# A change to a kernel

A Trainium2 kernel in raw Bass. Each change is traced through the code before it is run; then its result is given, and at the end why.

## The inputs

From the reference program:

~~~python
kernel_name = 'mk_xattn_ffn_d2_seqx_r8_7acc7f'
~~~

The reference program's inputs, by name, type and shape:

~~~text
x: float32 [8, 256, 128]
ctx_1024: float32 [8, 256, 128]
mask_Bx16xS2_ik1: int32 [8, 16, 256]
L0_xattn_Wq: float32 [128, 128]
L0_xattn_bq: float32 [128]
L0_xattn_Wk: float32 [128, 128]
L0_xattn_bk: float32 [128]
L0_xattn_Wv: float32 [128, 128]
L0_xattn_bv: float32 [128]
L0_ffn_W_router: float32 [128, 8]
L0_ffn_b_router: float32 [8]
L0_ffn_W1: float32 [8, 128, 512]
L0_ffn_b1: float32 [8, 512]
L0_ffn_W2: float32 [8, 512, 128]
L0_ffn_b2: float32 [8, 128]
L1_xattn_w_q: float32 [1024, 128]
L1_xattn_w_k: float32 [1024, 128]
L1_xattn_w_v: float32 [1024, 128]
L1_xattn_w_o: float32 [128, 1024]
L1_ffn_W_gate: float32 [128, 8]
L1_ffn_Wg: float32 [8, 128, 352]
L1_ffn_Wu: float32 [8, 128, 352]
L1_ffn_Wd: float32 [8, 352, 128]
~~~

## The kernel

This version passes the check below. Parts that the changes do not touch are left out, as marked.

~~~python
from contextlib import ExitStack
import numpy as np
import concourse.bass as bass
import concourse.mybir as mybir
from concourse.alu_op_type import AluOpType as ALU
F32, F32R, BF16 = mybir.dt.float32, mybir.dt.float32r, mybir.dt.bfloat16
I32, U32 = mybir.dt.int32, mybir.dt.uint32
ACT = mybir.ActivationFunctionType
AX = mybir.AxisListType.X
P = 128
B, S, D, H = 8, 256, 128, 16
QT = S // P
# ... lines 13 to 19 left out
E, TOPK = 8, 2
F0, F1 = 512, 352
C0 = F0 // P
C1 = -(-F1 // P)
# ... lines 24 to 73 left out
def program(nc, a, out):
    xs = [nc.dram_tensor(f"dispatch{n}", (ROWS, PAY), F32, kind="Internal").ap() for n in range(2)]
    yc = [nc.dram_tensor(f"results{n}", (TOPK * T, D), F32, kind="Internal").ap() for n in range(2)]
    with ExitStack() as ctx:
# ... lines 78 to 92 left out
        stage = sb("stage", [P, 2, 1024])
        w_up = sb("w_up", [P, E * 2 * 2 * F1], F32R)
# ... lines 95 to 131 left out
        before = sb("before", [1, NTILE])
# ... lines 133 to 141 left out
        nb1 = sb("nb1", [P, 2, 2, 2])
        rs1 = sb("rs1", [P, 2, 2, 2])
        rc1 = sb("rc1", [P, 2, 2, 2])
        def cst(name):
            return cf[:, slice(*_c[name])]
        def cstb(name):
            return cb[:, slice(*_b[name])]
        ident = cst("ident")
        maskraw = work[0:H, 8192:8192 + T].bitcast(I32).rearrange("h (b s) -> h b s", b=B)
        dest = cst("dest").rearrange("p (t c) -> p t c", c=TOPK)
        maskb = work[0:H, 13312:14336].bitcast(BF16).rearrange("h (b s) -> h b s", b=B)
        b2_bc = work[:, 12288:13312]
        mx0 = work[:, 14336:14848].rearrange("p (g t n) -> p g t n", g=2, t=QT)
        scratch = ybuf[0:1, :, :, :, :].rearrange("p r c t d -> p (r c t d)")
        lots = scratch[:, 0:E * T // P].rearrange("p (e n) -> p e n", e=E)
        past = scratch[:, 256:256 + NTILE * E].rearrange("p (n e) -> p n e", e=E)
        pastn = scratch[:, 640:640 + NTILE * E].rearrange("p (n e) -> p n e", e=E)
        wqk = ra[:, 0:2048].rearrange("p (w l n) -> p w l n", w=2, l=2)
        qb = ra[:, 2048:4096].rearrange("p (r g n) -> p r g n", r=2, g=G)
        kb = ra[:, 4096:6144].rearrange("p (r g n) -> p r g n", r=2, g=G)
        v0 = work[:, 0:2048].rearrange("p (r t h n) -> p r t h n", r=2, t=QT, h=H)
        pt0 = work[:, 2048:6144].rearrange("p (h n) -> p h n", h=8)
        ot0 = work[:, 6144:8192].rearrange("p (r g n) -> p r g n", r=2, g=G)
        w1p = ra[:, :].rearrange("p (w l n) -> p w l n", w=3, l=2)
        qt1 = work[:, 0:4096].rearrange("p (r m n) -> p r m n", r=2, m=M1)
        kt1 = work[:, 4096:8192].rearrange("p (r m n) -> p r m n", r=2, m=M1)
        v1 = work[:, 8192:12288].rearrange("p (r t n) -> p r t n", r=2, t=QT)
        p1 = work[:, 12288:13824].rearrange("p (r h n) -> p r h n", r=2, h=2)
        pt1 = work[:, 13824:15360].rearrange("p (r h n) -> p r h n", r=2, h=2)
        ot1 = work[:, 15360:17408].rearrange("p (m n) -> p m n", m=M1)
        xt = work[:, 0:4 * PAY].rearrange("p (r n) -> p r n", r=4)
        he = work[:, 1024:2048].rearrange("p (r n) -> p r n", r=2)
        ht = work[:, 2048:3072].rearrange("p (r n) -> p r n", r=2)
        hb = work[:, 3072:4096].rearrange("p (r n) -> p r n", r=2)
        ye = work[:, 4096:4096 + 4 * D].rearrange("p (r n) -> p r n", r=4)
        sg = work[:, 5120:5120 + 2 * F1].rearrange("p (r n) -> p r n", r=2)
        yfin = work[:, 8192:12288].rearrange("p (c t d) -> p c t d", c=TOPK, t=TT)
        once = """consts_in bias_in xa_in xb_in wv_in wr_in wo_in b1_in b2_in mask_in
# ... lines 180 to 186 stand in the diff
                     pay_ready=B, pay_dest=2 * B, pay_copy=B, t2_psum=B, t2_evac=B, lg_psum=B, lg_done=B, top_done=5 * B,
                     hot_done=B, hotb_done=B, diff_done=B, exp_done=B, wts_den=B, wts_one=B, wts_done=B, pfx_psum=B,
                     pos_done=B, slot_chain=3 * B, slot_ready=B, sent0=256, sent1=256, table=19, table_ready=1, ends_ready=1,
                     e_x=NTILE, e_xhi=NTILE, e_xlo=NTILE, e_h=NTILE, e_hs=0, e_hcopy=NTILE, e_ht=NTILE,
                     e_htev=NTILE, e_y=NTILE, e_yev=NTILE, e_dst=NTILE, comb_one=B, comb=B, y_in0=128, y_in1=128)
        for k in range(4):
            twice.update({f"xe_in{k}": 4 * NTILE, f"es_out{k}": 4 * NTILE})
        s = {n: ctx.enter_context(nc.semaphore(n)) for n in [*once, *twice]}
        def after(l, name, count):
            return s[name], count + l * twice[name]
        block = ctx.enter_context(nc.Block())
        def settle(eng):
            eng.sem_inc(s[{nc.sync: "passed_sp", nc.vector: "passed_ve"}.get(eng, "passed_po")], 1)
        def no(b):
            return 2 * b[0] + b[1]
        def par(b):
            return b[1] % 2
        def half(b):
            return b[0] + b[1] // 2
        def off(b, d):
            return (b[0], b[1] + d)
        def tno(t):
            return 4 * t[0] + t[1]
        def tq(t):
            return t[0] + t[1] // 4
# ... lines 212 to 222 stand in the diff
            if not (isinstance(count, int) and count <= 0):
                eng.wait_ge(sem, count)
        def batches(eng, body):
            body((0, -1))
            body((0, 0))
            with eng.Fori(0, 2) as i:
                body((i, 1))
                body((i, 2))
            for k in (5, 6, 7, 8):
                body((0, k))
        def steps(eng, step, begin=lambda i: None):
            table = begin(0)
            for k in range(4):
                step((0, k), k, table)
            with eng.Fori(1, NTILE // 4) as i:
                table = begin(i)
                for k in range(4):
                    step((i, k), 4, table)
            table = begin(NTILE // 4)
            for k in range(3):
                step((0, NTILE + k), NTILE + k, table)
        def experts_of(eng, l, i):
            return eng.value_load(tile_e[0:1, l, bass.ds(i, 1)], min_val=0, max_val=8 ** 6 - 1)
        def expert(table, t, d):
            return (table >> (3 * (t[1] % 4 - d + 3))) & 7
        def live(known, d):
            return known - d >= 0 and (known < NTILE or known - d < NTILE)
        @block.sync
        def _(sp):
            sp.dma_start(cf[:, :], a["cf"]).then_inc(s["consts_in"], 16)
            sp.dma_start(x_sb[:, 0:4, :], a["x"][0:4 * P, :].rearrange("(t p) d -> p t d", p=P)).then_inc(s["xa_in"], 16)
            sp.dma_start(ct[:, 0, :], a["ctxT"][:, 0:S]).then_inc(s["ctx_in0"], 16)
            sp.dma_start(cbi[:, :], a["cb"]).then_inc(s["cb_ready"], 16)
            sp.dma_start(wv0[:, :], a["wv0"]).then_inc(s["wv_in"], 16)
            sp.dma_start(ct[:, 1, :], a["ctxT"][:, S:2 * S]).then_inc(s["ctx_in1"], 16)
            sp.dma_start(bv_bc[:, :], a["bv"].to_broadcast([P, D])).then_inc(s["wv_in"], 16)
            sp.dma_start(x_sb[:, 4:TT, :], a["x"][4 * P:T, :].rearrange("(t p) d -> p t d", p=P)).then_inc(s["xb_in"], 16)
            sp.dma_start(wr[:, 0, :], a["wr0"]).then_inc(s["wr_in"], 16)
# ... lines 261 to 275 left out
            with sp.Fori(0, 3) as i:
                for k in (2, 3):
                    context(0, (i, k))
            def tiles(l):
# ... lines 280 to 290 left out
                with sp.Fori(1, NTILE // 4) as i:
# ... lines 292 to 310 left out
            with sp.Fori(0, 3) as i:
# ... lines 312 to 323 left out
        def _(pe):
# ... lines 325 to 425 left out
            def body0(b):
                c, c2, d = off(b, 1), off(b, 2), off(b, -1)
# ... lines 428 to 441 left out
                        if ahead(b, 0):
                            pe.wait_ge(s["qm_ready"], 2 * no(b) + 2)
                        else:
                            pe.wait_ge(*after(0, "pos_done", no(d)))
                        untranspose0(d, 0)
                    if n == 3 and ahead(b, -1):
                        untranspose0(d, 1)
                    if n == 4 and ahead(b, 1):
                        values0(c)
                    if n == 6 and ahead(b, 2):
                        need(pe, s["qm_ready"], 2 * no(b) + 2)
                        need(pe, s["o_mul"], 2 * no(d) + 2)
                        need(pe, *after(0, "x_split", no(c) + 1))
                        transpose_x(0, c2, None)
                    if n == 8 and ahead(b, 1):
                        if ahead(b, 2):
                            pe.wait_ge(*after(0, "x_split", no(c2) + 1))
                        else:
                            pe.wait_ge(s["o_mul"], 2 * no(d) + 2)
                        transpose_max(c, 0)
                    if n in (5, 9, 13) and ahead(b, 0):
                        mix0(b, n // 4 - 1)
                    if n in (9, 11) and ahead(b, 2):
                        project0(c2, (n - 9) // 2)
                    if n == 10 and ahead(b, -1):
                        transpose_t2(0, d, (s["qm_ready"], 2 * no(c) + 1) if ahead(b, 1) else (s["o_mul"], 2 * no(d) + 2))
                    if n == 11 and ahead(b, -1):
                        logits(0, d, None)
                    if n == 14 and ahead(b, -1):
                        prefix(0, d, None)
            transpose_x(0, (0, 0), None)
            pe.wait_ge(s["cb_ready"], 16)
            pe.wait_ge(s["wqk_split"], 1)
            pe.wait_ge(s["mask_ready"], 1)
            pe.wait_ge(s["wv_in"], 32)
            pe.wait_ge(s["wr_in"], 48)
            project0((0, 0), 0)
            project0((0, 0), 1)
# ... lines 480 to 486 stand in the diff
                    pe.wait_ge(s["he_pad"], 1)
                cc, ff = (C1, F1) if l else (C0, F0)
                def step(t, known, table):
                    e_up = expert(table, t, 1) if live(known, 1) else None
                    e_dn = expert(table, t, 3) if live(known, 3) else None
                    if live(known, 0):
                        pe.wait_ge(*after(l, f"xe_in{t[1] % 4}", 16 * (tq(t) + 1)))
                        if known:
                            pe.wait_ge(*after(l, "e_xlo", tno(t)))
                        pe.transpose(ps[:, 0, 0:P], xt[:, t[1] % 4, 0:D], ident).then_inc(s["e_x"], 1)
                    if live(known, 1):
                        u = off(t, -1)
                        pe.wait_ge(*after(l, "e_xlo", tno(u) + 1))
                        if known > 2:
                            pe.wait_ge(*after(l, "e_hcopy", tno(u) - 1))
                        for half_ in range(2 if l else 1):
                            bk = 1 + 2 * par(u) + half_ if l else 1 + par(u)
                            for n, (i, j) in enumerate(((0, 0), (1, 0), (0, 1))):
                                w = w_up[:, bass.ds(e_up * (ff * (4 if l else 2)) + (2 * half_ + j) * ff, ff)]
                                mm = pe.matmul(ps[:, bk, 0:ff], ex[:, par(u), i, :], w, start=(n == 0), stop=(n == 2))
                        mm.then_inc(s["e_h"], 1)
                    if live(known, 2):
                        u = off(t, -2)
                        pe.wait_ge(*after(l, "e_hcopy", tno(u) + 1))
                        if known > 3:
                            pe.wait_ge(*after(l, "e_htev", tno(u) - 1))
                        for k in range(cc):
                            tr = pe.transpose(ps[:, 5 + par(u), k * P:(k + 1) * P], he[:, par(u), k * P:(k + 1) * P], ident)
                        tr.then_inc(s["e_ht"], 1)
                    if live(known, 3):
                        u = off(t, -3)
                        pe.wait_ge(*after(l, "e_htev", tno(u) + 1))
                        if known > 3:
                            pe.wait_ge(*after(l, "e_yev", tno(u)))
                        for k in range(cc):
                            mm = pe.matmul(ps[:, 7, 0:D], ht[:, par(u), k * P:(k + 1) * P],
                                           w_dn[:, bass.ds(e_dn * (cc * D) + k * D, D)], start=(k == 0), stop=(k == cc - 1))
                        mm.then_inc(s["e_y"], 1)
# ... lines 525 to 548 left out
            def scores1(b, pp, first):
                if pp == 0:
                    pe.wait_ge(*after(1, "qk_ready", 8 * no(b) + 8))
                if not (first and pp < 2):
                    pe.wait_ge(s["s_exp"], 8 * no(b) + pp - 1)
# ... lines 554 to 563 left out
                mm.then_inc(s["s_psum"], 1)
            def turn1(b, pp, first):
                n = 8 * no(b) + pp
                pe.wait_ge(s["s_norm"], n + 1)
                if not (first and pp == 0):
                    pe.wait_ge(s["pt_evac"], n)
# ... lines 570 to 572 left out
                tr.then_inc(s["pt_psum"], 1)
            def mix1(b, pp, first):
                n = 8 * no(b) + pp
                pe.wait_ge(s["pt_evac"], n + 1)
                if pp == 0:
                    pe.wait_ge(s["v1_evac"], 4 * no(b) + 4)
# ... lines 579 to 589 left out
            def output1(b, free):
# ... lines 591 to 596 left out
                mm.then_inc(s["op_psum"], 1)
            pe.wait_ge(s["wl_split"], 3)
# ... lines 599 to 602 left out
            def vv(c, n):
                return (s["v1_evac"], 4 * no(c) + n)
# ... lines 605 to 612 left out
            def body1(b, ahead, behind):
                first = no(b) == 0 if isinstance(b[0], int) else False
                c, d = off(b, 1), off(b, -1)
# ... lines 616 to 669 left out
        def _(act):
            act.dma_start(stage[:, 0, :], a["wqk"]).then_inc(s["wqk_in"], 16)
# ... lines 672 to 674 left out
            def x_high(l, c):
                act.wait_ge(*after(l, "xt_psum", no(c) + 1))
                act.activation(hl[:, par(c), 0, 0, :], m[:, 0:S], ACT.Copy).then_inc(s["x_hi"], 1)
# ... lines 678 to 691 left out
            def take_out0(b, hf):
                act.wait_ge(*after(0, "pv_psum", 4 * no(b) + 2 * hf + 2))
                act.activation(ot0[:, par(b), 2 * hf:2 * hf + 2, :], ps[:, 6, :].rearrange("p (g n) -> p g n", g=2),
                               ACT.Copy).then_inc(s["pv_evac"], 1)
            def t2_out(l, b):
                act.wait_ge(*after(l, "t2_psum", no(b) + 1))
                act.activation(xnt[:, :], m[:, 0:S], ACT.Copy).then_inc(s["t2_evac"], 1)
# ... lines 699 to 702 left out
            act.activation(wqk[:, :, 0, :], stage[:, 0, :].rearrange("p (w n) -> p w n", w=2), ACT.Copy).then_inc(s["wqk_hi"], 1)
            act.wait_ge(s["mask_in"], 16)
            act.activation(maskb[:, :, :], maskraw, ACT.Copy).then_inc(s["mask_ready"], 1)
            act.wait_ge(s["consts_in"], 16)
            act.wait_ge(s["bias_ready"], 2)
            def body0(b):
                c, c2, d = off(b, 1), off(b, 2), off(b, -1)
# ... lines 710 to 720 left out
                    if n in (9, 11) and ahead(b, 2):
                        low_base(c2, (n - 9) // 2)
                    if n == 10 and ahead(b, -1):
                        t2_out(0, d)
                    if n == 15 and ahead(b, -1):
                        weight_exp(0, d)
            x_high(0, (0, 0))
            low_base((0, 0), 0)
            low_base((0, 0), 1)
            batches(act, body0)
            def experts(l):
                def step(t, known, table):
                    if live(known, 0):
                        act.wait_ge(*after(l, "e_x", tno(t) + 1))
                        if known > 1:
                            act.wait_ge(*after(l, "e_h", tno(t) - 1))
                        act.activation(ex[:, par(t), 0, :], ps[:, 0, 0:P], ACT.Copy).then_inc(s["e_xhi"], 1)
                    if live(known, 1):
                        u = off(t, -1)
                        act.wait_ge(*after(l, "e_h", tno(u) + 1))
                        if l == 0:
                            if known > 2:
                                act.wait_ge(*after(l, "e_ht", tno(u) - 1))
                            act.activation(he[:, par(u), :], ps[:, 1 + par(u), :], ACT.Copy).then_inc(s["e_hcopy"], 1)
                        else:
                            if known > 2:
                                act.wait_ge(*after(l, "e_hcopy", tno(u) - 1))
                            act.activation(sg[:, par(u), :], ps[:, 1 + 2 * par(u), 0:F1], ACT.Silu).then_inc(s["e_hs"], 1)
                steps(act, step)
            for w in range(3):
                act.wait_ge(s[f"st_in{w % 2}"], 16 * (E // 2 + 1 + w // 2))
                act.activation(w1p[:, w, 0, :], stage[:, w % 2, :], ACT.Copy).then_inc(s["wl_hi"], 1)
            experts(0)
            def qk_out(c, u, bank=7):
                act.wait_ge(*after(1, "qk_psum", 8 * no(c) + u + 1))
                dst = (kt1 if u // 4 else qt1)[:, par(c), 2 * (u % 4):2 * (u % 4) + 2, :]
                act.activation(dst, ps[:, bank, :].rearrange("p (k n) -> p k n", k=2), ACT.Copy).then_inc(s["qk_ready"], 1)
            def v_out(c, n, bank=7):
# ... lines 759 to 764 stand in the diff
                if not (first and pp < 2):
                    act.wait_ge(s["pt_psum"], n - 1)
                    act.wait_ge(s["s_rec"], n - 1)
                for e in range(2):
                    bk = ps[:, 2 * (pp % 2) + e, :]
                    for t, cols in ((0, slice(0, P)), (1, slice(P, 3 * P))):
                        ac = act.activation(p1[:, pp % 2, e, cols], bk[:, cols], ACT.Exp, scale=SC1,
                                            bias=nb1[:, pp % 2, e, t:t + 1], accum_out=rs1[:, pp % 2, e, t:t + 1])
                ac.then_inc(s["s_exp"], 1)
            def take_out1(b, k, first=False):
                act.wait_ge(*after(1, "pv_psum", 8 * no(b) + 2 * k + 2))
                if k == 0 and not first:
                    act.wait_ge(s["op_psum"], no(b))
                act.activation(ot1[:, 2 * k:2 * k + 2, :], ps[:, 6, :].rearrange("p (k n) -> p k n", k=2),
                               ACT.Copy).then_inc(s["pv_evac"], 1)
            def prologue1():
                c = (0, 0)
                x_high(1, c)
                for u in range(8):
                    qk_out(c, u, u)
                for n in range(4):
                    v_out(c, n, 4 + n)
            def body1(b, ahead, behind):
                first = no(b) == 0 if isinstance(b[0], int) else False
                c, d = off(b, 1), off(b, -1)
                for p in range(M1):
                    if ahead:
                        if p == 0:
                            x_high(1, c)
                        elif p in (1, 2, 3, 4):
# ... lines 795 to 800 stand in the diff
                    if p in (4, 6):
                        take_out1(b, p // 2 - 2, first)
                    if ahead and p in (0, 1, 2, 4):
# ... lines 804 to 813 stand in the diff
                t2_out(1, b)
                weight_exp(1, b)
            pipeline(act, prologue1, body1, epilogue1)
            experts(1)
            for q in range(4):
                act.wait_ge(s["fin_sum"], q + 1)
                dst = out[q * T // 4:(q + 1) * T // 4, :].rearrange("(t p) d -> p t d", p=P)
                act.dma_start(dst, x_sb[:, q * TT // 4:(q + 1) * TT // 4, :]).then_inc(s["out_done"], 16)
            act.wait_ge(s["out_done"], 64)
        @block.vector
        def _(ve):
            m = ps[:, 7, :]
            def stats(l, c, z, parts=(0, 1)):
                if 0 in parts:
                    settle(ve)
                    for t in range(QT):
                        ve.bn_stats(bn6[:, z, t, :], tokens(c, t)).then_inc(s[f"ln_stats{z}"], 1)
                if 1 in parts:
                    ve.wait_ge(*after(l, f"ln_stats{z}", 4 * no(c) + 2))
                    settle(ve)
                    for t in range(QT):
                        ve.bn_aggr(mv[:, z, t, :], bn6[:, z, t, :]).then_inc(s[f"ln_stats{z}"], 1)
            def normalise(l, c, z, dst, ready):
                ve.wait_ge(*after(l, f"rs_ready{z}", no(c) + 1))
                for t in range(QT):
                    op = ve.tensor_scalar(dst(t), tokens(c, t), mv[:, z, t, 0:1], rstd[:, z, t:t + 1], ALU.subtract, ALU.mult)
                op.then_inc(s[ready], 1)
                ve.wait_ge(*after(l, ready, no(c) + 1))
            def tokens(b, t):
                return x_sb[:, bass.ds(QT * no(b) + t, 1), :].rearrange("p a d -> p (a d)")
            def norm_in(l, c, used=True):
                if used:
                    ve.wait_ge(*after(l, "xt_psum", no(c) - 1))
                normalise(l, c, 0, lambda t: xn[:, par(c), t, :], "xn_ready")
            def norm_out(l, b, used):
                if used:
                    ve.wait_ge(*after(l, f"sent{par(b)}", 16 * QT * TOPK * half(b)))
                normalise(l, b, 1, lambda t: pay[:, par(b), t, 0, 0:D], "pay_ready")
            def x_low(l, c):
                ve.wait_ge(*after(l, "x_hi", no(c) + 1))
                ve.tensor_tensor(hl[:, par(c), 0, 1, :], m[:, 0:S], hl[:, par(c), 0, 0, :], ALU.subtract).then_inc(s["x_split"], 1)
            def qk0(c, u):
                w, gp = 1 - u % 2, u // 2
                ve.wait_ge(s["qk_chi"], 4 * no(c) + u + 1)
                for gi in range(2):
                    g = 2 * gp + gi
                    op = ve.scalar_tensor_tensor(out=(kb if w else qb)[:, par(c), g, :], in0=ps[:, BANK0[u], gi * S:(gi + 1) * S],
                                                 scalar=bias0[:, w, g:g + 1], in1=chib[:, gi, :],
                                                 op0=ALU.add, op1=ALU.subtract)
# ... lines 863 to 892 left out
            def choose(l, b, parts=range(6)):
# ... lines 894 to 906 left out
                if 2 in parts:
# ... lines 908 to 911 left out
                    ve.tensor_tensor(dlt[:, :], top[:, :, 1], top[:, :, 0], ALU.subtract).then_inc(s["diff_done"], 1)
# ... lines 913 to 955 left out
            def table(l):
# ... lines 957 to 965 left out
                link(ve.tensor_tensor(cnt[:, :], base[one, l, :], cst("region")[one, :], ALU.subtract))
# ... lines 967 to 975 left out
                link(ve.tensor_tensor(before[:, :], cst("tile")[one, :], before[:, :], ALU.subtract))
# ... lines 977 to 1000 left out
            def body0(b):
                c, c2, c3, d = off(b, 1), off(b, 2), off(b, 3), off(b, -1)
# ... lines 1003 to 1073 left out
            ve.tensor_tensor(wqk[:, :, 1, :], stage[:, 0, :].rearrange("p (w n) -> p w n", w=2), wqk[:, :, 0, :],
                             ALU.subtract).then_inc(s["wqk_split"], 1)
# ... lines 1076 to 1083 left out
            def experts(l):
# ... lines 1085 to 1087 left out
                else:
                    ve.memset(he[:, :, F1:FP1], 0.0).then_inc(s["he_pad"], 1)
                def step(t, known, table):
                    e2 = expert(table, t, 2) if l == 0 and live(known, 2) else None
                    e3 = expert(table, t, 3) if l == 0 and live(known, 3) else None
                    if live(known, 0):
                        ve.wait_ge(*after(l, "e_xhi", tno(t) + 1))
                        ve.tensor_tensor(ex[:, par(t), 1, :], ps[:, 0, 0:P], ex[:, par(t), 0, :], ALU.subtract).then_inc(s["e_xlo"], 1)
                    if l == 1 and live(known, 1):
                        u = off(t, -1)
# ... lines 1098 to 1100 left out
                        ve.tensor_tensor(he[:, par(u), 0:F1], sg[:, par(u), :], ps[:, 2 + 2 * par(u), 0:F1], ALU.mult).then_inc(s["e_hcopy"], 1)
                    if live(known, 2):
                        u = off(t, -2)
# ... lines 1104 to 1114 left out
                    if live(known, 3):
                        u = off(t, -3)
                        ve.wait_ge(*after(l, "e_y", tno(u) + 1))
                        if not (known < 4 or (isinstance(u[0], int) and tno(u) < 4)):
# ... lines 1119 to 1124 left out
            for w in range(3):
                ve.wait_ge(s["wl_hi"], w + 1)
                ve.tensor_tensor(w1p[:, w, 1, :], stage[:, w % 2, :], w1p[:, w, 0, :], ALU.subtract).then_inc(s["wl_split"], 1)
# ... lines 1128 to 1143 left out
            def row_max1(b, pp, first):
                n = 8 * no(b) + pp
                r = pp % 2
                ve.wait_ge(s["s_psum"], n + 1)
                ve.tensor_reduce(mx1[:, r, :, :], ps[:, 2 * r:2 * r + 2, 0:3 * P].rearrange("p h (c n) -> p h c n", c=3),
                                 AX, ALU.max).then_inc(s["s_max"], 1)
                ve.wait_ge(s["s_max"], 2 * n + 1)
                ve.tensor_tensor(mx1[:, r, :, 1], mx1[:, r, :, 1], mx1[:, r, :, 2], ALU.max).then_inc(s["s_max"], 1)
                ve.wait_ge(s["s_max"], 2 * n + 2)
                if not (first and pp < 2):
                    ve.wait_ge(s["s_exp"], n - 1)
                ve.tensor_scalar(nb1[:, r, :, :], mx1[:, r, :, 0:2], -SC1, None, ALU.mult).then_inc(s["s_nb"], 1)
            def recip1(b, pp, first):
                n = 8 * no(b) + pp
                r = pp % 2
                ve.wait_ge(s["s_exp"], n + 1)
                if not (first and pp < 2):
                    ve.wait_ge(s["s_norm"], n - 1)
                ve.reciprocal(rc1[:, r, :, :], rs1[:, r, :, :]).then_inc(s["s_rec"], 1)
            def pt_out(b, pp, first):
                n = 8 * no(b) + pp
                ve.wait_ge(s["pt_psum"], n + 1)
                if not (first and pp < 2):
                    ve.wait_ge(*after(1, "pv_psum", n - 1))
                ve.tensor_copy(pt1[:, pp % 2, :, :], ps[:, 4:6, 0:3 * P]).then_inc(s["pt_evac"], 1)
            def attend1(b):
                ve.wait_ge(s["op_psum"], no(b) + 1)
                for t in range(QT):
                    ve.tensor_tensor(tokens(b, t), tokens(b, t), m[:, t * P:(t + 1) * P], ALU.add).then_inc(s["x_add"], 1)
                ve.wait_ge(*after(1, "x_add", 2 * no(b) + 2))
            def body1(b, ahead, behind, more=True):
                first = no(b) == 0 if isinstance(b[0], int) else False
                c, d = off(b, 1), off(b, -1)
                for p in range(M1):
                    if p == 4 and behind:
                        attend1(d)
                    if p == 6 and behind:
                        norm_out(1, d, not (isinstance(d[0], int) and no(d) < 2))
                    if p == 0 and ahead:
                        x_low(1, c)
                    if p == 7 and behind:
                        choose(1, d, (0,))
                    row_max1(b, p, first)
                    if p >= 1:
                        recip1(b, p - 1, first)
                    elif behind:
                        recip1(d, 7, False)
                    if p == 4 and behind:
                        stats(1, d, 1)
                    if p == 7 and behind:
                        choose(1, d, range(1, 6))
                    if p >= 2:
                        pt_out(b, p - 2, first)
                    elif behind:
                        pt_out(d, 6 + p, False)
                    if p == 1 and more:
# ... lines 1200 to 1205 stand in the diff
            def epilogue1(b):
                recip1(b, 7, False)
                pt_out(b, 6, False)
                pt_out(b, 7, False)
                attend1(b)
                stats(1, b, 1)
                norm_out(1, b, True)
                choose(1, b)
                place(1, b)
                table(1)
                weigh(1, b)
            enter1((0, 0))
            norm_in(1, (0, 0), False)
            x_low(1, (0, 0))
            enter1((0, 1))
            norm_in(1, (0, 1), False)
            body1((0, 0), True, False)
            with ve.Fori(0, 2) as i:
                for k in (1, 2):
                    body1((i, k), True, True)
            body1((0, 5), True, True)
            body1((0, 6), True, True, False)
            body1((0, 7), False, True, False)
            epilogue1((0, 7))
            experts(1)
            for q in range(4):
                ve.wait_ge(s[f"fin_in{q}"], 16 * TOPK)
                for ch in range(TOPK):
                    for t in range(q * TT // 4, (q + 1) * TT // 4):
                        op = ve.scalar_tensor_tensor(out=x_sb[:, t, :], in0=yfin[:, ch, t, :], scalar=wts[:, 1, t, ch:ch + 1],
                                                     in1=x_sb[:, t, :], op0=ALU.mult, op1=ALU.add)
                    if ch == 0:
                        op.then_inc(s["fin_one"], 1)
                        ve.wait_ge(s["fin_one"], q + 1)
                op.then_inc(s["fin_sum"], 1)
        @block.gpsimd
        def _(po):
            po.memset(blank[:, 0:D], 0.0).then_inc(s["blank_set"], 1)
# ... lines 1244 to 1247 left out
            def context_split(l, c):
# ... lines 1249 to 1252 left out
                po.tensor_tensor(hl[:, par(c), 1, 1, :], ct[:, par(c), :], hl[:, par(c), 1, 0, :], ALU.subtract).then_inc(s["ctx_split"], 1)
# ... lines 1254 to 1258 left out
                    nonlocal k
                    k += 1
                    op.then_inc(s[ch], 1)
                    po.wait_ge(*after(l, ch, n0 + k))
                    settle(po)
                po.wait_ge(*after(l, f"ln_stats{z}", 4 * no(c) + 4))
                settle(po)
                link(po.tensor_scalar(v, mv[:, z, :, 1], EPS, None, ALU.add))
                link(po.tensor_scalar(vh, v, -0.5, None, ALU.mult))
                link(po.tensor_scalar(y.bitcast(I32), v.bitcast(I32), -0.5, float(0x5F3759DF), ALU.mult, ALU.add))
                for n in range(3):
                    link(po.tensor_tensor(t, y, y, ALU.mult))
                    link(po.tensor_tensor(t, t, vh, ALU.mult))
                    link(po.tensor_scalar(t, t, 1.5, None, ALU.add))
                    op = po.tensor_tensor(y, t, y, ALU.mult)
                    if n < 2:
                        link(op)
                op.then_inc(s[f"rs_ready{z}"], 1)
            po.wait_ge(s["xa_in"], 16)
            inverse_root(0, (0, 0), 0)
            context_split(0, (0, 0))
            po.wait_ge(s["v0_clear"], 1)
            po.memset(v0[:, :, :, :, DK0], 1.0).then_inc(s["v0_ready"], 1)
            inverse_root(0, (0, 1), 0)
            had = [0, 0]
            def load(q, src, n):
                po.dma_start(stage[:, q % 2, 0:n], src(q)).then_inc(s[f"st_in{q % 2}"], 16)
                had[q % 2] += 1
            def split_piece(src, n, q, more):
                if more:
                    load(q + 1, src, n)
                po.wait_ge(s[f"st_in{q % 2}"], 16 * had[q % 2])
                hi, lo, st = w_up[:, 2 * q * n:(2 * q + 1) * n], w_up[:, (2 * q + 1) * n:(2 * q + 2) * n], stage[:, q % 2, 0:n]
                po.tensor_copy(hi, st).then_inc(s["st_split"], 1)
                split[0] += 1
                po.wait_ge(s["st_split"], split[0])
                po.tensor_tensor(lo, st, hi, ALU.subtract).then_inc(s["wup_split"], 1)
                po.wait_ge(s["wup_split"], split[0])
# ... lines 1297 to 1311 stand in the diff
                settle(po)
                for t in range(QT):
                    for ch in range(TOPK):
                        po.indirect_dma_start(xs[l], bass.IndirectOffsetOnAxis(ap=sloti[:, par(b), t, ch:ch + 1], axis=0),
                                              pay[:, par(b), t, ch, :], None, bounds_check=ROWS - 1,
                                              oob_is_err=False).then_inc(s[f"sent{par(b)}"], 16)
            def sends(l, body):
                po.wait_ge(s[f"slots_blank{l}"], 16)
                body((0, 0), True, False)
                with po.Fori(0, 2) as i:
                    for k in (1, 2):
                        body((i, k), True, True)
                for b in (5, 6, 7):
                    body((0, b), b < 6, True)
            def body0(b):
                if ahead(b, 2):
                    need(po, *after(0, "qk_psum", 4 * no(b) + 4))
                    settle(po)
                    context_split(0, off(b, 2))
                if ahead(b, -1):
                    inverse_root(0, off(b, -1), 1)
# ... lines 1333 to 1338 stand in the diff
                    load(q0, piece0, F0)
                    for q in range(q0, q0 + E // 2):
                        split_piece(piece0, F0, q, q + 1 < q0 + E // 2)
                if isinstance(b[0], int) and no(b) == 6:
                    for w in range(2):
                        po.dma_start(stage[:, w, :], a["w1p"][:, w * 1024:(w + 1) * 1024]).then_inc(s[f"st_in{w}"], 16)
                        had[w] += 1
            po.wait_ge(s["slots_blank0"], 16)
            batches(po, body0)
            po.wait_ge(s["wl_split"], 1)
            po.dma_start(stage[:, 0, :], a["w1p"][:, 2048:3072]).then_inc(s["st_in0"], 16)
            had[0] += 1
            def experts(l):
                def scatter(u):
                    po.wait_ge(*after(l, "e_dst", tno(u) + 1))
                    po.wait_ge(*after(l, "e_yev", tno(u) + 1))
                    settle(po)
                    k = u[1] % 4
                    po.indirect_dma_start(yc[l], bass.IndirectOffsetOnAxis(ap=dsti[:, k:k + 1], axis=0), ye[:, k, :], None,
                                          bounds_check=TOPK * T - 1, oob_is_err=False).then_inc(s[f"es_out{k}"], 16)
                def step(t, known, table):
                    if live(known, 3):
                        scatter(off(t, -3))
                    if live(known, 0):
                        k = t[1] % 4
                        po.wait_ge(*after(l, f"xe_in{k}", 16 * (tq(t) + 1)))
                        if not (known < 4):
                            po.wait_ge(*after(l, f"es_out{k}", 16 * tq(t)))
                            settle(po)
                        po.tensor_copy(dsti[:, k:k + 1], xt[:, k, D:PAY].bitcast(U32)).then_inc(s["e_dst"], 1)
                steps(po, step)
            experts(0)
            context_split(1, (0, 0))
            def norm1(b, pp):
                n = 8 * no(b) + pp
                r = pp % 2
                po.wait_ge(s["s_rec"], n + 1)
                po.tensor_tensor(p1[:, r, :, 0:P], p1[:, r, :, 0:P], rc1[:, r, :, 0:1].broadcast_to([P, 2, P]), ALU.mult)
# ... lines 1377 to 1385 stand in the diff
                        inverse_root(1, off(b, 2), 0)
                    if pp == 3 and behind:
                        inverse_root(1, off(b, -1), 1)
                    if pp == 4 and more:
# ... lines 1390 to 1397 stand in the diff
            context_split(1, (0, 1))
            inverse_root(1, (0, 1), 0)
# ... lines 1400 to 1405 stand in the diff
_OUT = (B, S, D)
def kernel(**inputs):
    import concourse.bacc as bacc
    from concourse.bass_utils import run_bass_kernel_spmd
    v = {n: np.asarray(x) for n, x in inputs.items()}
    f, cbv = constants()
    bands = np.zeros((2, G, P), np.float32)
    wband = np.zeros((2, G, P, D), np.float32)
    for w, n in ((0, "q"), (1, "k")):
        for h in range(H):
            g, j = divmod(h, HB)
            for r in range(3):
                rows = slice(32 * j + DK0 * r, 32 * j + DK0 * (r + 1))
                bands[w, g, rows] = v[f"L0_xattn_b{n}"][h * DK0:(h + 1) * DK0]
                wband[w, g, rows] = v[f"L0_xattn_W{n}"][h * DK0:(h + 1) * DK0]
    bands[0, :, 25::32] = 1
    bands[1, :, 24::32] = -MASKED0
    for g in range(G):
        bands[1, g, 26 + g::32] = 1
    wd = np.zeros((E, FP1, D), np.float32)
    wd[:, :F1] = v["L1_ffn_Wd"]
    up = np.stack([v["L1_ffn_Wg"], v["L1_ffn_Wu"]], 2)
    arrays = {
        "cf": f,
        "cb": (cbv.view(np.uint32) >> 16).astype(np.uint16).view(np.int32),
        "x": v["x"].reshape(T, D),
        "ctxT": v["ctx_1024"].reshape(T, D).T,
        "mask": v["mask_Bx16xS2_ik1"].transpose(1, 0, 2),
        "wqk": wband.transpose(3, 0, 1, 2).reshape(D, 2 * G * P),
        "bias0": bands.transpose(2, 0, 1),
        "wv0": v["L0_xattn_Wv"].T,
        "bv": v["L0_xattn_bv"].reshape(1, D),
        "wr0": v["L0_ffn_W_router"],
        "wr1": v["L1_ffn_W_gate"],
        "br": v["L0_ffn_b_router"].reshape(1, E),
        "w1": v["L0_ffn_W1"].transpose(1, 0, 2).reshape(D, E * F0),
        "b1t": v["L0_ffn_b1"].reshape(E, C0, P).transpose(2, 0, 1),
        "w2": v["L0_ffn_W2"].reshape(E, C0, P, D).transpose(2, 0, 1, 3).reshape(P, E * C0 * D),
# ... lines 1444 to 1446 left out
        "wgu": up.transpose(1, 0, 2, 3).reshape(D, E * 2 * F1),
# ... lines 1448 to 1456 left out
~~~

## The check

Each version is built for the chip and then run in the instruction-level simulator with its race detector on. The run must end, and the outputs must be finite and agree with the reference within bounds. A version can fail by a data race, a semaphore race, a deadlock, NaN or inf, wrong values, a read of memory that it has not written, or a refusal by the build. The simulator fills memory that was never written with NaN and refuses most reads of bytes that still belong to an earlier tile.

## Change 1, to the kernel above

~~~diff
--- before.py
+++ after.py
@@ -180,7 +180,7 @@
             st_in0 st_in1 wqk_in wqk_hi he_pad wqk_split wup_split st_split w2_in wd_in
             cb_ready mask_ready v0_clear v0_ready bias_ready blank_set blank_ready slots_blank0 slots_blank1
             qk_chi v_evac a_psum a_max mt_psum qm_ready b_psum b_exp ot_psum o_rec o_mul base_set mx_clear
-            s_psum s_max s_nb s_exp s_rec s_norm pt_psum pt_evac v1_evac op_psum wl_hi wl_split fin_in0 fin_in1 fin_in2 fin_in3 fin_one fin_sum out_done
+            s_psum s_max s_nb s_exp s_rec s_norm pt_psum pt_evac v1_evac op_psum wl_hi wl_split up_in0 up_in1 up_hi up_lo fin_in0 fin_in1 fin_in2 fin_in3 fin_one fin_sum out_done
             passed_sp passed_ve passed_po""".split()
         twice = dict(ctx_in0=64, ctx_in1=64, ctx_hi=B, ctx_split=B, ln_stats0=4 * B, ln_stats1=4 * B, rs_chain0=14 * B, rs_chain1=14 * B, rs_ready0=B, rs_ready1=B, xn_ready=B, xt_psum=B, x_hi=B, x_split=B,
                      qk_psum=4 * B, qk_ready=4 * B, v_psum=B, pv_psum=4 * B, pv_evac=2 * B, x_add=2 * B,
@@ -212,11 +212,17 @@
         def pipeline(eng, prologue, body, epilogue):
             prologue()
             body((0, 0), True, False)
-            with eng.Fori(0, 3) as i:
+            with eng.Fori(0, 2) as i:
                 body((i, 1), True, True)
                 body((i, 2), True, True)
-            body((0, 7), False, True)
+            for k in (5, 6, 7):
+                body((0, k), k < 7, True)
             epilogue((0, 7))
+        def pieces(b):
+            q0 = {0: 0, 5: 4, 6: 8, 7: 12}.get(no(b)) if isinstance(b[0], int) else None
+            return [] if q0 is None else list(range(q0, q0 + 4))
+        def piece_parts(q):
+            return stage[:, q % 2, 0:F1], w_up[:, 2 * q * F1:(2 * q + 1) * F1], w_up[:, (2 * q + 1) * F1:(2 * q + 2) * F1]
         def ahead(b, d):
             return not isinstance(b[0], int) or 0 <= no(b) + d < B
         def need(eng, sem, count):
@@ -480,7 +486,7 @@
             batches(pe, body0)
             def experts(l):
                 pe.wait_ge(*after(l, "table_ready", 1))
-                pe.wait_ge(s["wup_split"], E if l == 0 else 3 * E)
+                pe.wait_ge(s["up_lo" if l else "wup_split"], 2 * E if l else E)
                 pe.wait_ge(s["wd_in" if l else "w2_in"], 16)
                 pe.wait_ge(*after(l, "pos_done", B))
                 if l == 1:
@@ -759,6 +765,12 @@
                 t, hf = divmod(n, 2)
                 act.wait_ge(*after(1, "v_psum", 4 * no(c) + n + 1))
                 act.activation(v1[:, par(c), t, hf * 512:(hf + 1) * 512], ps[:, bank, :], ACT.Copy).then_inc(s["v1_evac"], 1)
+            def load_piece(q):
+                if q:
+                    act.wait_ge(s["wl_split"] if q == 1 else s["up_lo"], 3 if q == 1 else q - 1)
+                act.dma_start(stage[:, q % 2, 0:F1], a["wgu"][:, q * F1:(q + 1) * F1]).then_inc(s[f"up_in{q % 2}"], 16)
+            act.wait_ge(s["wl_split"], 3)
+            load_piece(0)
             def exps1(b, pp, first):
                 n = 8 * no(b) + pp
                 act.wait_ge(s["s_nb"], n + 1)
@@ -795,6 +807,8 @@
                             qk_out(c, {1: 1, 2: 3, 3: 5, 4: 6}[p])
                         elif p in (5, 6):
                             v_out(c, 2 * p - 10)
+                    if p == 7 and ahead:
+                        v_out(c, 3)
                     exps1(b, p, first)
                     if p in (0, 2) and behind:
                         take_out1(d, 2 + p // 2)
@@ -804,10 +818,16 @@
                         qk_out(c, {0: 0, 1: 2, 2: 4, 4: 7}[p])
                     if p == 6 and behind:
                         t2_out(1, d)
-                    if ahead and p in (5, 7):
-                        v_out(c, p // 2 * 2 - 3)
+                    if p == 5 and ahead:
+                        v_out(c, 1)
                     if p == 7 and behind:
                         weight_exp(1, d)
+                    for q in pieces(b)[p:p + 1]:
+                        if q + 1 < 2 * E:
+                            load_piece(q + 1)
+                        act.wait_ge(s[f"up_in{q % 2}"], 16 * (q // 2 + 1))
+                        st, hi, _ = piece_parts(q)
+                        act.activation(hi, st, ACT.Copy).then_inc(s["up_hi"], 1)
             def epilogue1(b):
                 take_out1(b, 2)
                 take_out1(b, 3)
@@ -1200,6 +1220,10 @@
                         enter1(off(b, 2))
                     if p == 4 and more:
                         norm_in(1, off(b, 2))
+                    for q in pieces(b)[p:p + 1]:
+                        ve.wait_ge(s["up_hi"], q + 1)
+                        st, hi, lo = piece_parts(q)
+                        ve.tensor_tensor(lo, st, hi, ALU.subtract).then_inc(s["up_lo"], 1)
                     if p == 7 and behind:
                         place(1, d)
                         weigh(1, d)
@@ -1297,15 +1321,14 @@
             split = [0]
             def piece0(q):
                 return a["w1"][:, q * F0:(q + 1) * F0]
-            def piece1(q):
-                return a["wgu"][:, q * F1:(q + 1) * F1]
-            def send(l, b):
+            def pack(l, b):
                 po.wait_ge(*after(l, "pay_ready", no(b) + 1))
                 settle(po)
                 for t in range(QT):
                     po.tensor_copy(pay[:, par(b), t, :, D].bitcast(U32),
                                    dest[:, bass.ds(QT * no(b) + t, 1), :].rearrange("p a c -> p (a c)")).then_inc(s["pay_dest"], 1)
                 po.tensor_copy(pay[:, par(b), :, 1, 0:D], pay[:, par(b), :, 0, 0:D]).then_inc(s["pay_copy"], 1)
+            def send(l, b):
                 po.wait_ge(*after(l, "pay_dest", 2 * no(b) + 2))
                 po.wait_ge(*after(l, "pay_copy", no(b) + 1))
                 po.wait_ge(*after(l, "slot_ready", no(b) + 1))
@@ -1333,6 +1356,7 @@
                 if ahead(b, 3):
                     inverse_root(0, off(b, 3), 0)
                 if ahead(b, -1):
+                    pack(0, off(b, -1))
                     send(0, off(b, -1))
                 if isinstance(b[0], int) and no(b) in (0, 5):
                     q0 = E // 2 * (no(b) // 5)
@@ -1377,9 +1401,6 @@
                 po.tensor_tensor(p1[:, r, :, P:3 * P], p1[:, r, :, P:3 * P], rc1[:, r, :, 1:2].broadcast_to([P, 2, 2 * P]),
                                  ALU.mult).then_inc(s["s_norm"], 1)
             def body1(b, more, behind):
-                q0 = {0: 0, 5: 4, 6: 8, 7: 12}.get(no(b)) if isinstance(b[0], int) else None
-                if q0 is not None:
-                    load(q0, piece1, F1)
                 for pp in range(M1):
                     norm1(b, pp)
                     if pp == 2 and more:
@@ -1390,8 +1411,8 @@
                         po.wait_ge(*after(1, "v_psum", 4 * no(b) + 4))
                         settle(po)
                         context_split(1, off(b, 2))
-                    if q0 is not None and pp < 4:
-                        split_piece(piece1, F1, q0 + pp, pp < 3)
+                    if pp == 6 and behind:
+                        pack(1, off(b, -1))
                 if behind:
                     send(1, off(b, -1))
             inverse_root(1, (0, 0), 0)
@@ -1400,6 +1421,7 @@
             po.wait_ge(s["wl_split"], 3)
             sends(1, body1)
             inverse_root(1, (0, 7), 1)
+            pack(1, (0, 7))
             send(1, (0, 7))
             experts(1)
     return nc
~~~

### Trace

1. Hunks in order.
 - Semaphores `up_in0 up_in1 up_hi up_lo` are added.
 - `pipeline` becomes `Fori(0, 2)` plus static batches 5, 6, 7; `pieces` and `piece_parts` are added.
 - PE `experts(1)` waits on `up_lo` at 2*E, and `experts(0)` on `wup_split` at E.
 - ScalarE gains `load_piece` (stage DMA) and, in steps p 0..3 of four batches, a Copy into the hi columns of `w_up`.
 - ScalarE `v_out(c, 3)` moves ahead of `exps1(b, 7)`.
 - VectorE gains the lo subtraction.
 - GpSimd loses `piece1` and its splits. `send` is divided into `pack` and `send`, with `pack` at pp 6, in `body0`, and before the final `send`.

2. Does the new `pipeline` cover each batch once? Static 0; trips i=0 give 1 and 2; i=1 gives 3 and 4; then 5, 6, 7. `k < 7` gives ahead True, True, False. The old form gave 0, 1..6, 7 with the same flags. Parity uses b[1]%2: (0,5) is 1, (0,6) is 0, (0,7) is 1, as 2i+k requires. PE and ScalarE therefore keep their batch counts.

3. Piece numbering. `pieces` gives 0..3 in batch 0, 4..7 in 5, 8..11 in 6, 12..15 in 7; inside Fori b[0] is no int, so the list is empty. VectorE runs (0,0), two trips of (i,1),(i,2), then (0,5), (0,6), (0,7), so the same 16 pieces come in the same order. `up_lo` ends at 16, equal to 2*E. The columns run to 2*16*352 = 11264, the width `E * 2 * 2 * F1` of `w_up`. Even blocks are hi and odd blocks lo, as before. `wup_split` now receives only layer 0's 8, which equals E.

4. Can a stage slot be overwritten while still read? Piece 0 goes to slot 0 after `act.wait_ge(s["wl_split"], 3)`; VectorE's third w1p subtraction, its last reader, has then finished. Slot 1 was last read for w=1, below the same count. Piece q >= 2 waits `up_lo >= q - 1`, which counts pieces 0..q-2, so the previous occupant's lo is done, and its hi was done before that lo began. Piece 2: `up_lo >= 1`; piece 15: `up_lo >= 14`, meaning piece 13 is done. The layer-0 splits on GpSimd precede the w1p loads in its queue behind `wup_split` waits. The slots are safe.

5. Semaphore counting for the DMAs. Piece q waits `up_in{q%2} >= 16*(q//2+1)`: 16, 16, 32, 32, up to 128. The Trainium skill's DMA page warns that two DMAs in flight on one semaphore can meet a wait with mixed increments. Here piece q+2 is issued only after `up_lo >= q+1`, hence after the wait on piece q. One transfer is in flight per semaphore, and `up_hi` and `up_lo` each have one incrementing engine.

6. Could ScalarE's hi writes hit layer-0 weights still used by PE? In `experts(0)` on ScalarE, step (0, NTILE) has u = NTILE-1 and waits `e_h` at NTILE. The skill states that matmuls complete in program order, so the up matmuls of every tile are done. The hi write follows on that queue, and the lo write follows `up_hi`. PE's layer-1 read waits `up_lo` 16, which carries hi through VectorE's `up_hi >= 16`. Every byte has a writer before its first read.

7. Operand legality: ScalarE Copy from F32 stage to the F32R `w_up`, then a VectorE subtract, has all operands in SBUF from partition 0. The DMA is issued from ScalarE, a legal HWDGE issuer, with no cast visible in the printed lines. The column count is 352, inside a 1024-wide slot.

8. Does the interlock of ScalarE and VectorE deadlock? Batch 0, p=0: ScalarE issues load 1 behind `wl_split`, already met, then writes hi 0; VectorE's p=0 ends on `up_hi >= 1`. p=1: ScalarE needs `up_lo >= 1`, produced at the end of VectorE p=0. p=3: load 4 needs `up_lo >= 3`, from VectorE p=2. So ScalarE at p needs VectorE only through p-1, and VectorE at p needs ScalarE through p.

9. The indirect cycle through PE: VectorE p is held until ScalarE has run its `qk_out` and `take_out1` of p. For a batch with `behind`, p=0 has `take_out1(d, 2)` at `pv_psum` 8no(d)+6. That needs `pt_evac` of d up to pp 5, made in d's p=7. p=2 has `take_out1(d, 3)`, needing d's pp 7, evacuated in VectorE p=1. p=2 of VectorE evacuates pp 0 before its lo. The PE body that interleaves the projections is left out; nothing printed closes a cycle.

10. `v_out(c, 3)` before `exps1(b, 7)`. Order is now 0, 1 at p=5, 2 at p=6, 3 at p=7, so `v1_evac` still counts in sequence. Is the old v1 data still read? `take_out1(d, 3)` at p=2 waited `pv_psum` 8no(d)+8, after the last mix of that parity. Could PE withhold `v_psum` until the eighth exponent? The printed PE waits that need it are in later work, such as `turn1(b, 7)` via `s_norm`, and `scores1(c, 1)`. `scores1(c, 0)` needs only 8no(b)+7. The issue place of the fourth value group is left out, so this stays a small doubt.

11. `pack` at pp 6. It waits `pay_ready` of d, set by VectorE `norm_out(1, d)` at the start of p=6; that needs `rs_ready1`, from `inverse_root` at pp 3, and `sent` of d-2, issued at the end of GpSimd's previous body. `norm1(b, 6)` ahead of it needs `recip1(b, 6)` in VectorE p=7, whose earlier lines do not wait for `pack`. No cycle follows.

12. Pay overwrite: VectorE has waited on `sent{par}` for d's slot before `pay_ready`, and `pack` follows that. `send` still waits `pay_dest` 2no+2, `pay_copy` no+1 and `slot_ready`, with `settle` before the indirect DMAs. Layer 0 calls both together. Batch 7 gets `pack(1, (0, 7))` after its `inverse_root`, which VectorE's epilogue `norm_out` needs first. Each batch is packed once.

13. Do the removed GpSimd splits take away a needed wait? Their waits covered only `st_in`, `st_split` and `wup_split`, for stage and `w_up`, now governed by steps 4 to 6. `norm1` keeps `s_rec`, and `context_split` keeps `v_psum` 4no(b)+4. `piece1` has no remaining printed use. Four semaphores on 131 stay under the 256 on the core, of which some are reserved.

14. Weighing: no race, miscount or illegal operand follows from the printed lines. The riskiest new access is the hi write into `w_up` over layer-0 weights, closed by the wait on `e_h` at NTILE. The remaining risk is a cycle through PE's unprinted body, by the moved `v_out` or the `up_hi` wait. The version is forecast to pass.

Verdict before the run: it passes the check (chance of passing: 85 in 100).

### Result

The version passed the check.

## Why change 1 passed

A near version deadlocked:

~~~text
DeadlockException: Deadlock detected!
simulate(): machine quiescent with 26 timeline(s) still parked — deadlock:
  core 0 I-10854: parked on SemWait { wait: SyncWait { sync_type: semaphore, id: 146, ant_name: Some("s_rec"), wait_mode: sem_ge_imm, wait_value: Some(41), wait_reg: None }, receive_overhead_ns: 35 }
  core 0 I-3202: parked on SemWait { wait: SyncWait { sync_type: semaphore, id: 183, ant_name: Some("qk_ready"), wait_mode: sem_ge_reg, wait_value: None, wait_reg: Some("PE_tmp_3199") }, receive_overhead_ns: 29 }
[cut]
~~~

From that version to this one:

~~~diff
--- before.py
+++ after.py
@@ -213,8 +213,9 @@
             prologue()
             body((0, 0), True, False)
-            with eng.Fori(0, 3) as i:
+            with eng.Fori(0, 2) as i:
                 body((i, 1), True, True)
                 body((i, 2), True, True)
-            body((0, 7), False, True)
+            for k in (5, 6, 7):
+                body((0, k), k < 7, True)
             epilogue((0, 7))
         def pieces(b):
~~~

The place that could break is the pairing of ScalarE and VectorE over pieces. `pieces(b)` returns an empty list unless `isinstance(b[0], int)`, so both engines must meet batches 5, 6 and 7 with a static index. VectorE already calls `body1((0, 5), True, True)`. The line that makes ScalarE agree is `for k in (5, 6, 7):` after `with eng.Fori(0, 2) as i:` in `pipeline`.

The near version kept `Fori(0, 3)`, so ScalarE ran batches 1 to 6 with a loop index and skipped pieces 4 to 11. At batch 5, p=0, VectorE does `recip1(d, 7, False)`, which brings `s_rec` to 40, and then waits `up_hi` at 5 while only 4 increments exist. It never reaches `recip1(b, 0)`. GpSimd's `norm1` for batch 5, pp 0 then waits `s_rec` at 8*5+1 = 41, the printed value. ScalarE stops at its next exponent, short of `s_nb`, so PE likely parks on `qk_ready`; its register value is not printed.

The rule comes from the code: an engine that waits on a per-piece count needs the producer to execute that same piece.

On a chip. No chip run of this version is shown, and a pass in the simulator leaves that open.

The trace in hindsight. Steps 2 and 3 decided it: batches 5, 6, 7 are static and pieces vanish inside a Fori.

Step 8 is false in "ScalarE at p needs VectorE only through p-1": `exps1` waits `s_nb` at n+1, made by `row_max1` in VectorE's own p. That call precedes the `up_hi` wait, so no cycle follows.

Step 11 is false in "issued at the end of GpSimd's previous body": body b sends b-1, so d-2 = b-3 is sent at the end of body b-2; the previous body sends d-1.

Steps 9 and 10 rested on PE's left-out body, and step 11 partly on the left-out `choose`. The pass settles in the simulator the doubt about a cycle through the moved `v_out` or `up_hi`.

To carry over. When work is selected by a static loop index and split across engines, check that every engine's loop leaves the same batches unrolled; otherwise the producer skips a piece on which the consumer waits.
